# A change to a kernel

A Trainium2 kernel in Tile. Each change is traced through the code before it is run; then its result is given, and at the end why.

## The inputs

The reference program's inputs, by name, type and shape:

~~~text
x: float32 [64, 32, 256]
ctx_512: float32 [64, 257, 128]
L0_xattn_Wq: float32 [256, 1024]
L0_xattn_Wk: float32 [128, 1024]
L0_xattn_Wv: float32 [128, 1024]
L0_xattn_Wo: float32 [1024, 256]
L0_xattn_bo: float32 [256]
L0_attn_Wq: float32 [256, 256]
L0_attn_bq: float32 [256]
L0_attn_Wk: float32 [256, 256]
L0_attn_bk: float32 [256]
L0_attn_Wv: float32 [256, 256]
L0_attn_bv: float32 [256]
L0_attn_Wo: float32 [256, 256]
L0_attn_bo: float32 [256]
L0_attn_nrope_freq: float32 [1]
L0_ffn_Wr: float32 [8, 256]
L0_ffn_br: float32 [8]
L0_ffn_Wl1: float32 [8, 256, 1024]
L0_ffn_bl1: float32 [8, 1024]
L0_ffn_Wl2: float32 [8, 512, 256]
L0_ffn_bl2: float32 [8, 256]
L0_ffn_biases_N: float32 [8]
~~~

## The kernel

This version passes the check below. Parts that the changes do not touch are left out, as marked.

~~~python
import math
from contextlib import ExitStack
import concourse.bass as bass
import concourse.tile as tile
from concourse import mybir
from concourse.masks import make_identity
from concourse._compat import with_exitstack
FP = mybir.dt.float32
U32 = mybir.dt.uint32
AF = mybir.ActivationFunctionType
ALU = mybir.AluOpType
AX = mybir.AxisListType
PSUM = bass.MemoryType.PSUM
# ... lines 14 to 18 left out
P = 128
D = 256
TOK = 2048
NT = TOK // P
SEQ = 32
# ... lines 24 to 26 left out
MC = 2
ML = MC * P
XH = 16
HD = 64
AH = 4
NE = 8
HID = 512
# ... lines 34 to 36 left out
B1 = 4 * HID
W1LEN = B1 + 8
W2LEN = 5 * D
WBUF = 3
EARLY = 12
# ... lines 42 to 47 stand in the diff
SDT_L = (BASE - MIN_L * BASE) * 2.0
ANGLE = 2.0 * math.pi / (SEQ - 1)
QK_SCALE = HD**-0.5
Q4 = 4
@with_exitstack
# ... lines 53 to 75 left out
):
    nc = tc.nc
    ctx.enter_context(tc.manual_schedule(engines={SP, PE}))
    const = ctx.enter_context(tc.tile_pool(name="const", bufs=1))
    def load(dst, src):
        nc.sync.dma_start(out=dst, in_=src)
    def later(dst, src):
        nc.gpsimd.dma_start(out=dst, in_=src)
    ident = const.tile([P, P], FP, name="ident")
# ... lines 85 to 91 left out
    xbo_bc = const.tile([P, D], FP, name="xbo_bc")
    last_sb = const.tile([P, NB], FP, name="last_sb")
    awqkv_sb = const.tile([P, 2, 3 * D], FP, name="awqkv_sb")
    awo_sb = const.tile([P, 2, D], FP, name="awo_sb")
    abqkv_bc = const.tile([P, 3 * D], FP, name="abqkv_bc")
    abo_bc = const.tile([P, D], FP, name="abo_bc")
# ... lines 98 to 101 left out
    cos = const.tile([P, 1, 16], FP, name="cos")
    sin = const.tile([P, 1, 16], FP, name="sin")
# ... lines 104 to 119 left out
    xp_ = ctx.enter_context(tc.tile_pool(name="xs", bufs=6))
# ... lines 121 to 123 left out
    qp = scoring.enter_context(tc.tile_pool(name="q", bufs=2, side="right"))
# ... lines 125 to 128 left out
    class Table:
# ... lines 130 to 135 left out
        def formed(self, pool, n, done, name):
# ... lines 137 to 168 left out
            _, begin = over_blocks(ALU.mult, past, nb.to_broadcast(wide), "begin")
# ... lines 170 to 181 left out
            if done:
                _, many = over_blocks(ALU.mult, self.mine, count.to_broadcast(wide), "many")
                _, gone = over_blocks(ALU.mult, self.mine, done.done.to_broadcast(wide), "gone")
# ... lines 185 to 198 left out
            def differ(a, b, part):
                lo, hi = eb[:, a : b - 1, 0], eb[:, a + 1 : b, 0]
                dst = self.other[:, a + 1 : b]
                if part:
                    lo, hi = eb[:, a:b, 0], eb[:, a:b, 0]
                    lo = lo.rearrange("p (q j) -> p q j", j=part)[:, :, :-1]
                    hi = hi.rearrange("p (q j) -> p q j", j=part)[:, :, 1:]
                    dst = self.other[:, a:b].rearrange("p (q j) -> p q j", j=part)[:, :, 1:]
# ... lines 207 to 224 left out
            if done:
                place = small([n], "place")
# ... lines 227 to 251 left out
    with attn:
        ps_g = attn.enter_context(tc.tile_pool(name="ps_g", bufs=4, space=PSUM))
        vp = attn.enter_context(tc.tile_pool(name="v", bufs=2))
        ptp = attn.enter_context(tc.tile_pool(name="pt", bufs=2))
        t2p = attn.enter_context(tc.tile_pool(name="t2", bufs=2))
        wk = attn.enter_context(tc.tile_pool(name="wk", bufs=2))
        w1 = attn.enter_context(tc.tile_pool(name="w1", bufs=1))
        sm = attn.enter_context(tc.tile_pool(name="sm", bufs=4))
        xs, kvs = {}, {}
        def load_x(t):
            xs[t] = xp_.tile([P, D], FP, tag="x", name=f"x{t}")
# ... lines 263 to 274 left out
        load(wq_sb[:, :, : XH * HD // 2], wq_v[:, :, : XH * HD // 2])
        load(wk_sb, xwk_t.rearrange("(c p) k -> p c k", p=P))
        load(wq_sb[:, :, XH * HD // 2 :], wq_v[:, :, XH * HD // 2 :])
# ... lines 278 to 285 left out
        load(xbo_bc, xbo.partition_broadcast(P))
        load(awqkv_sb, awqkv.rearrange("(c p) k -> p c k", p=P))
        load(abqkv_bc, abqkv.partition_broadcast(P))
        def gtile(shape, name):
# ... lines 290 to 301 stand in the diff
        def normed(t, name, xn=None):
            if (name, t) not in moments:
                moments_of(t, name)
            mv, rstd = moments.pop((name, t))
            if xn is None:
# ... lines 307 to 317 stand in the diff
            normed_q[t] = normed(t, "q")
        def q_turn(t):
            xqT[t] = q0.tile([P, 2, P], FP, tag="xqT", name=f"xqT{t}")
            transposed(xqT[t], normed_q.pop(t), 2, f"q{t}")
            q1[t] = q0.tile([P, XH // 2, P], FP, tag="q1", name=f"q1{t}")
            queries[t] = qp.tile([P, Q4, XH, SEQ], FP, tag="q", name=f"q{t}")
        def q_first(t, half):
            pq = gtile([P, 4, P], f"pq{t}_{half}")
            for i in range(4):
                c = 4 * half + i
                for k in range(2):
                    nc.tensor.matmul(
                        pq[:, i, :],
# ... lines 331 to 336 left out
        def q_products(t, half):
            pq = [gtile([P, 4, P], f"pk{t}_{half}_{r}") for r in range(2)]
# ... lines 339 to 349 left out
        def q_copies(t, half, pq, both=False):
            for r in range(2):
                dst = queries[t].rearrange("p b (c r) n -> p r c b n", r=2)
                copy = nc.vector.tensor_copy if both and r else nc.scalar.copy
# ... lines 354 to 357 left out
        def q_second(t, half, both=False):
            q_copies(t, half, q_products(t, half), both)
        probs, sums, turned, moved = {}, {}, {}, {}
# ... lines 361 to 364 left out
        def products(s, half):
# ... lines 366 to 369 left out
            if s % 2 == 0 and half == 0:
                turned[s // 2] = ptp.tile([P, Q4, 2, MC, P], FP, tag="pt", name=f"pt{s}")
# ... lines 372 to 394 left out
        def turn_one(s, half, i):
            t, b = divmod(s, Q4)
            pt = turned[s // 2][:, :, s % 2].rearrange("p q c (g n) -> p g c q n", n=SEQ)
# ... lines 398 to 402 left out
        def move(k, shared=False, apart=False):
            moved[k] = t2p.tile([P, Q4, 2, MC, P], FP, tag="t2", name=f"t2_{k}")
            src = turned.pop(k)
# ... lines 406 to 422 left out
        def ended(t):
# ... lines 424 to 426 left out
            diag = bass.AP(
# ... lines 428 to 434 left out
            load(inv_d[t].rearrange("h (k n) -> (h k) n", n=SEQ), ends[t][:, Q4, :])
        def load_scales(t, load=load):
            scales[t] = w1.tile([P, 2, XH * SEQ], FP, tag="scale", name=f"scale{t}")
            for r in range(2):
                load(
                    scales[t][r * HD : (r + 1) * HD],
                    inv_d[t]
                    .rearrange("(c r) x -> r c x", r=2)[r, :, : XH * SEQ]
                    .partition_broadcast(HD),
                )
        def load_last(t, load=load):
            for h4 in range(Q4):
                load(
                    u_ring[t % 3][h4 * 32 : h4 * 32 + 16, :],
                    u_last[h4, 16 * t : 16 * t + 16, :],
# ... lines 450 to 471 stand in the diff
        def v_products(t, par):
            if par == 0:
                values[t] = w1.tile([P, XH // 2, P], FP, tag="vT", name=f"vT{t}")
            pv = gtile([P, Q4, P], f"pv{t}_{par}")
            for g in range(Q4):
                for r in range(2):
                    h = Q4 * g + 2 * par + r
                    nc.tensor.matmul(
                        pv[r * HD : (r + 1) * HD, g, :],
                        wv_sb[:, h * HD : (h + 1) * HD],
                        mixed[t][:, h, :, :].rearrange("p b n -> p (b n)"),
                        start=True,
                        stop=True,
                    )
            return pv
        def v_scaled(t, par, pv):
            nc.vector.tensor_tensor(
                values[t].rearrange("p (g c) (b n) -> p c g b n", c=2, n=SEQ)[:, par],
                pv.rearrange("p g (b n) -> p g b n", n=SEQ),
                scales[t][:, par, :].rearrange("p (b g n) -> p g b n", g=Q4, n=SEQ),
                ALU.mult,
            )
        def biased(t, name, bias):
            xb = wk.tile([P, D], FP, tag="xb", name=f"{name}xb{t}")
            nc.gpsimd.tensor_tensor(xb, xs[t], bias, ALU.add)
            return xb
        def x_out(t, xb=None):
            x_summed(t, x_products(t), xb or biased(t, "", xbo_bc))
        def x_products(t):
            po = gtile([P, D], f"po{t}")
            for c in (0, 2, 4, 6, 1, 3, 5, 7):
                nc.tensor.matmul(
                    po, values[t][:, c, :], wo_sb[:, c, :], start=(c == 0), stop=False
                )
            nc.tensor.matmul(
                po,
                ends[t][:, :Q4, :].rearrange("p b n -> p (b n)"),
                u_ring[t % 3],
                start=False,
                stop=True,
            )
            return po
        def x_summed(t, po, xb):
            nc.vector.tensor_tensor(xs[t], po, xb, ALU.add)
        diag = [w1.tile([P, AH, P], FP, tag=f"diag{i}", name=f"diag{i}") for i in range(2)]
        for d in diag:
            nc.gpsimd.memset(d, 0.0)
        sa = {}
# ... lines 520 to 551 stand in the diff
        def a_soft(t, among_scores=False):
            qkT = sa[t]["qkT"]
            pr = wk.tile([P, AH, SEQ], FP, tag="apr", name=f"apr{t}")
            nmx = sm.tile([P, 2, 2], FP, tag="amx", name=f"amx{t}")
            asum = sm.tile([P, AH, 1], FP, tag="asums", name=f"asums{t}")
            tiles = []
            if among_scores:
                both = ps_s.tile([P, 2, 512], FP, tag="s", name=f"pss{t}")
            for par in range(2):
                if among_scores:
                    pss = both[:, par, : 2 * SEQ].rearrange("p (h n) -> p h n", n=SEQ)
                else:
                    pss = gtile([P, 2, SEQ], f"pss{t}_{par}")
                tiles.append(pss)
                r = par * HD
                for hh in range(2):
                    for b in range(4):
                        nc.tensor.matmul(
                            pss[b * SEQ : (b + 1) * SEQ, hh, :],
                            qkT[r : r + HD, hh, b * SEQ : (b + 1) * SEQ],
                            qkT[r : r + HD, 2 + hh, b * SEQ : (b + 1) * SEQ],
                            start=True,
                            stop=True,
                        )
# ... lines 576 to 581 stand in the diff
                    nc.scalar.activation(
                        pr[:, a, :], tiles[par][:, hh, :], AF.Exp,
                        bias=nmx[:, par, hh : hh + 1], accum_out=asum[:, a, :],
                    )
            yield
            inv = sm.tile([P, AH, 1], FP, tag="ainv", name=f"ainv{t}")
            nc.vector.reciprocal(inv, asum)
            nc.vector.tensor_tensor(pr, pr, inv.to_broadcast([P, AH, SEQ]), ALU.mult)
            yield
            dg = diag[t % 2]
            for b in range(4):
# ... lines 593 to 619 stand in the diff
                load(out[t * P : (t + 1) * P, :], xs[t])
            r_rows(t)
        def r_rows(t):
            xr = wk.tile([P, RW], FP, tag="xr", name=f"xr{t}")
            normed(t, "r", xr[:, 0:D])
            nc.gpsimd.tensor_copy(xr[:, RW - 1 : RW], token[:, t : t + 1])
            rt[t] = {"xr": xr}
        def r_choose(t):
            for _ in r_chosen(t):
                pass
        def r_chosen(t):
            xr = rt[t]["xr"]
            sc = sm.tile([P, NE], FP, tag="rsc", name=f"rsc{t}")
            for e in range(NE):
                part = w1.tile([P, D], FP, tag="part", name=f"part{t}_{e}")
# ... lines 635 to 655 left out
            half = sm.tile([P, 1], FP, tag="rsum", name=f"rsum{t}")
# ... lines 657 to 665 left out
        def r_place(t):
            for _ in r_placed(t):
                pass
        def r_placed(t):
            xr, two, both = rt[t]["xr"], rt[t]["two"], rt[t]["both"]
            pk = gtile([P, NE], f"pkk{t}")
            nc.tensor.matmul(pk, before, both, start=True, stop=False)
            nc.tensor.matmul(pk, ones, seen, start=False, stop=True)
            yield
            at = sm.tile([P, 1, NE], FP, tag="rat", name=f"rat{t}")
            nc.vector.tensor_tensor(at[:, 0, :], pk, region[:, 0, :], ALU.add)
            nc.vector.tensor_tensor(seen, seen, both, ALU.add)
            nc.vector.tensor_tensor(two, two, at.to_broadcast([P, 2, NE]), ALU.mult)
            yield
            slot = sm.tile([P, 2], FP, tag="rslot", name=f"rslot{t}")
            nc.vector.tensor_reduce(slot, two, AX.X, ALU.add)
            slots = sm.tile([P, 2], U32, tag="rslots", name=f"rslots{t}")
            nc.vector.tensor_copy(slots, slot)
            yield
            for k in range(2):
                if k:
                    yield
                nc.gpsimd.indirect_dma_start(
                    out=routed[:, :],
                    out_offset=bass.IndirectOffsetOnAxis(ap=slots[:, k : k + 1], axis=0),
                    in_=xr,
                    in_offset=None,
                )
            rt.pop(t), sa.pop(t)
# ... lines 695 to 794 left out
                us = w1.tile([P, 2, D], FP, tag=("qkv", "qkT")[r], name=f"us{g2}_{r}")
# ... lines 796 to 817 left out
        NS = 4 * NT
        def has(t):
            return 0 <= t < NT
        with tc.manual_schedule(engines={DVE, ACT, POOL}):
# ... lines 822 to 906 left out
            x_out(0)
            ended(1)
            turn(7, 1)
            a_norm(0)
            move(3)
            mix(4)
        made, buffers, pools = [], [], {}
# ... lines 914 to 920 stand in the diff
                if into is None:
                    into = xp.tile([P, RW], FP, tag="xg", bufs=EARLY - 4, name=f"xg{self.name}")
                self.xg = into
                at = self.table.number(0, self.i, NE * CAP - P)
                load(self.xg, routed[bass.ds(at, P), :])
            def weights(self, k):
                if k == 0:
                    self.which = self.table.number(1, self.i, NE - 1)
                    self.fresh = self.table.number(2, self.i, 1)
                nc.sync.dma_start(
                    out=buffers[self.buffer][k],
                    in_=(wall1, wall2)[k][bass.ds(self.which * P, P), :],
                    cond=self.fresh > 0,
                )
            def bank(self, shape, tag, name):
                if self.psum is None:
                    return gtile(shape, f"{name}{self.name}")
                return self.psum.tile(
                    shape, FP, tag=tag, bufs=2 if tag == "y" else 1, name=f"{name}{self.name}"
                )
            def part(self, pool, shape, tag, lo, bufs=None):
                if self.place is not None:
                    a = self.place[:, lo : lo + math.prod(shape)]
# ... lines 944 to 954 stand in the diff
                nc.vector.tensor_tensor(gates, xg[:, D : D + NE], tb.mine[:, i, :], ALU.mult)
                nc.vector.tensor_reduce(tb.gate[:, i : i + 1], gates, AX.X, ALU.add)
                if tb.valid is None:
                    nc.vector.tensor_copy(tb.to[:, i : i + 1], xg[:, RW - 1 : RW])
                else:
                    nc.vector.scalar_tensor_tensor(
                        tb.to[:, i : i + 1], xg[:, RW - 1 : RW], tb.valid[:, i : i + 1],
                        tb.spare[:, i : i + 1], ALU.mult, ALU.add,
                    )
            def first_products(self, half):
                w = buffers[self.buffer][0]
                self.h = self.bank([P, 4, P], "ab"[half], f"p{half}_")
                for j in range(4):
                    for k in range(2):
                        lo = k * 2 * HID + (half * 4 + j) * P
                        nc.tensor.matmul(
                            self.h[:, j, :], w[:, lo : lo + P], self.xT[:, k, :],
                            start=(k == 0), stop=(k == 1),
                        )
            def activated(self, half):
                w = buffers[self.buffer][0]
                if half == 0:
                    self.sa = self.part("gp", [4, P], "sa", D)
                    for j in range(4):
                        nc.scalar.activation(
                            self.sa[:, j, :], self.h[:, j, :], AF.Silu,
                            bias=w[:, B1 + j : B1 + j + 1],
                        )
                else:
                    self.g = self.part("gp", [4, P], "g", 3 * D)
                    for j in range(4):
                        nc.vector.scalar_tensor_tensor(
                            self.g[:, j, :], self.h[:, j, :], w[:, B1 + 4 + j : B1 + 5 + j],
                            self.sa[:, j, :], ALU.add, ALU.mult,
                        )
                    self.gated()
# ... lines 991 to 997 stand in the diff
                    nc.scalar.activation(
                        self.sa[:, j, :], self.h[:, j, :], AF.Tanh,
                        bias=self.b[:, j : j + 1], scale=0.5,
                    )
                self.h0 = self.h
            def joined(self):
                w = buffers[self.buffer][0]
                nc.vector.tensor_scalar(self.sa, self.sa, 0.5, 0.5, ALU.mult, ALU.add)
                for j in range(4):
                    nc.vector.scalar_tensor_tensor(
                        self.sa[:, j, :], self.h0[:, j, :], w[:, B1 + j : B1 + j + 1],
# ... lines 1009 to 1014 stand in the diff
                w = buffers[self.buffer][1]
                self.py = self.bank([P, D], "y", "py")
                for j in range(4):
                    nc.tensor.matmul(
# ... lines 1019 to 1043 stand in the diff
            both = q0.tile([P, W1LEN + W2LEN], FP, tag="big", name="wbuf0")
            buffers.append((both[:, :W1LEN], both[:, W1LEN:]))
            order = ((0, 0), (0, 1), (1, 0), (2, 0), (0, 2), (1, 1), (2, 1), (0, 3), (1, 2))
            order += ((2, 2), (1, 3), (2, 3))
            blocks = [Block(early, q * (EARLY // WBUF) + j, q, None) for q, j in order]
            rows = q0.tile([P, 3, RW], FP, tag="q1", name="rows")
            blocks[0].gathered(q0.tile([P, RW], FP, tag="xqT", name="row0"))
            blocks[0].weights(0)
            blocks[0].weights(1)
# ... lines 1053 to 1055 left out
        def tile_of(T):
            z, a, o, n = T - 3, T - 2, T - 1, T + 1
            s = Q4 * T
            def do(step, t, *more):
                return step(t, *more) if has(t) else None
            def step(pieces, k=1):
                for _ in range(k):
                    if pieces:
                        next(pieces, None)
            def table():
# ... lines 1066 to 1069 left out
            lone = T == NT - 1
            if lone:
                block, follower = first_blocks[:2]
                block.place = qp.tile([P, Q4, XH, SEQ], FP, tag="q", name="place0").rearrange(
# ... lines 1074 to 1101 left out
            choice = do(r_chosen, z)
# ... lines 1103 to 1131 left out
            step(choice)
            a_heads(a)
# ... lines 1134 to 1136 left out
            if lone:
                block.second_products()
            soft = a_soft(a, True)
            step(soft)
            step(choice, 2)
            step(soft)
            turn_one(s + 2, 0, 0)
            step(choice)
            table()
            turn_one(s + 2, 0, 1)
# ... lines 1147 to 1153 stand in the diff
            products(s + 2, 1)
            exponentials(s + 2, 1)
            table()
            do(load_values, n)
            if T == NT - 2:
                first_blocks.extend(first_expert(begun[0]))
            xb = biased(o, "", xbo_bc)
            products(s + 3, 0)
            pk = do(q_products, n, 1)
            pv = [v_products(o, 0), v_products(o, 1)]
            step(soft)
            table()
            step(soft)
# ... lines 1167 to 1169 left out
            v_scaled(o, 0, pv[0])
            turn_one(s + 2, 1, 1)
            v_scaled(o, 1, pv[1])
            a_mix(a)
            scores(s + 3, 1)
            place = do(r_placed, z)
            step(place)
            po = x_products(o)
            turn_one(s + 3, 0, 0)
            step(place)
            turn_one(s + 3, 0, 1)
            step(place)
# ... lines 1182 to 1188 stand in the diff
            ended(T)
            left = move(s // 2 + 1, False, lone)
            do(q_norm, n + 1)
            x_summed(o, po, xb)
            mix(s)
            a_norm(o)
            if T < NT - 2:
# ... lines 1196 to 1204 stand in the diff
        early = begun[0]
        scoring.close()
        soon = ExitStack()
        with_tables = soon.enter_context(tc.tile_pool(name="tb", bufs=1, side="right"))
        wp = soon.enter_context(tc.tile_pool(name="w", bufs=1, side="right", reuse_waits="tile"))
        xp = soon.enter_context(tc.tile_pool(name="xp", bufs=3, side="right", reuse_waits="tile"))
        gp = soon.enter_context(tc.tile_pool(name="gp", bufs=2, side="right", reuse_waits="tile"))
        ps_e = soon.enter_context(tc.tile_pool(name="ps_e", bufs=1, space=PSUM, side="right"))
        buffers += [
# ... lines 1214 to 1216 left out
            )
            for i in range(1, WBUF)
        ]
        def steps(todo, k):
# ... lines 1221 to 1354 stand in the diff
        wp2 = ctx.enter_context(tc.tile_pool(name="w2", bufs=1, reuse_waits="tile"))
        ps_f = ctx.enter_context(tc.tile_pool(name="ps_f", bufs=1, space=PSUM))
        buffers += [
            (
                wp2.tile([P, W1LEN], FP, name=f"w1buf{WBUF + i}"),
                wp2.tile([P, W2LEN], FP, name=f"w2buf{WBUF + i}"),
# ... lines 1361 to 1363 left out
        banks = (ps_e, ps_f)
        third = (SURE + 2) // 3
        sure = [
            Block(final, q * third + j, WBUF + q, banks[(3 * j + q) % 2])
# ... lines 1368 to 1370 left out
        ]
        rest = [
            Block(final, i, (i - SURE) % WBUF, banks[i % 2]) for i in range(SURE, MOST)
        ]
# ... lines 1375 to 1387 stand in the diff
        while next(pieces) < EARLY - 2:
            pass
        first_blocks += sure
        loaded, used = False, None
        for k in pieces:
            if k == EARLY + 2 and not loaded:
                loaded = True
                for b in rest[:WBUF]:
                    b.weights(0)
                    b.weights(1)
            if k == EARLY + SURE - 4 and used is None:
                used = nc.values_load(
                    final.used[0:1, 0:1],
# ... lines 1401 to 1428 left out
def kernel(**inputs):
# ... lines 1430 to 1461 left out
    arrays, args = {}, []
    for name, v in laid.items():
        v = np.ascontiguousarray(v)
        arrays[f"in_{name}"] = v
        args.append(
            nc.dram_tensor(
# ... lines 1468 to 1470 left out
    args.append(nc.dram_tensor("out_x", (TOK + P, D), FP, kind="ExternalOutput").ap())
# ... lines 1472 to 1475 left out
~~~

## The check

Each version is built for the chip and then run in the instruction-level simulator with its race detector on. The run must end, and the outputs must be finite and agree with the reference within bounds. A version can fail by a data race, a semaphore race, a deadlock, NaN or inf, wrong values, a read of memory that it has not written, or a refusal by the build. The simulator fills memory that was never written with NaN and refuses most reads of bytes that still belong to an earlier tile. Tile gives a tile its slot at its first write; tiles of one tag take their slots in the order in which the code first writes them, while other ready work may be reordered; a deadlock over slots is found when the kernel is built. The race detector takes semaphore waits and drains, with what follows from them, as order. Queue order serves between TensorE's matmuls and transposes, except in the row-tile case below; on another engine it does not order a compute instruction's write after an earlier compute instruction's read, whatever the distance. It also counts as data races, when nothing orders them, two engines on one PSUM bank and 32-partition quadrant, reads included; two matmuls from different row tiles of one tiling mode into one bank and quadrant; and two Pool instructions in which different Q7 cores both read or both write the same 16 partitions, the cores being counted from each operand's start partition. A wait on an engine's compute instruction covers its earlier compute instructions. Most reads of SBUF or PSUM bytes last written under another tensor's name are refused, padding included.

## Change 1, to the kernel above

~~~diff
--- before.py
+++ after.py
@@ -42,6 +42,8 @@
 EARLY_TILE = 9
 SURE = 34 - EARLY
 MOST = NBK - EARLY
+DRAIN = (
+)
 EPS = 1e-5
 BASE = 10000.0
 MIN_L = 1.0 - 17 / 100.0
@@ -290,12 +292,15 @@
             return ps_g.tile(shape, FP, tag="g", name=name)
         moments = {}
         def moments_of(t, name):
+            at_once(moments_in_pieces(t, name))
+        def moments_in_pieces(t, name):
             st = sm.tile([P, 6], FP, tag="st", name=f"st{name}{t}")
             mv = sm.tile([P, 2], FP, tag="mv", name=f"mv{name}{t}")
             nc.vector.bn_stats(st, xs[t])
             nc.vector.bn_aggr(mv, st)
             ve = sm.tile([P, 1], FP, tag="ve", name=f"ve{name}{t}")
             nc.vector.tensor_scalar(ve, mv[:, 1:2], EPS, None, ALU.add)
+            yield
             rstd = sm.tile([P, 1], FP, tag="rstd", name=f"rstd{name}{t}")
             nc.gpsimd.tensor_tensor(rstd, ve, minus_half, ALU.pow)
             moments[name, t] = mv, rstd
@@ -307,11 +312,97 @@
                 xn = w1.tile([P, D], FP, tag="xn" + name, name=f"xn{name}{t}")
             nc.vector.tensor_scalar(xn, xs[t], mv[:, 0:1], rstd, ALU.subtract, ALU.mult)
             return xn
-        def transposed(dst, src, n, name):
-            pt = gtile([P, n, P], f"tr{name}")
-            for k in range(n):
-                nc.tensor.transpose(pt[:, k, :], src[:, k * P : (k + 1) * P], ident)
-            nc.scalar.copy(dst, pt)
+        def at_once(pieces):
+            for _ in pieces:
+                pass
+        def transposed(*args):
+            at_once(in_pieces.transposed(*args))
+        class in_pieces:
+            def transposed(dst, src, n, name):
+                pt = gtile([P, n, P], f"tr{name}")
+                for k in range(n):
+                    nc.tensor.transpose(pt[:, k, :], src[:, k * P : (k + 1) * P], ident)
+                yield
+                nc.scalar.copy(dst, pt)
+                yield
+            def mix(s):
+                t, b = divmod(s, Q4)
+                if b == 0:
+                    mixed[t] = w1.tile([P, XH, Q4, SEQ], FP, tag="cT", name=f"cT{t}")
+                pa = gtile([P, XH * SEQ], f"pa{s}")
+                for c in range(MC):
+                    nc.tensor.matmul(
+                        pa,
+                        kvs[t][1][:, b, c, :],
+                        moved[s // 2][:, :, s % 2, c, :],
+                        start=(c == 0),
+                        stop=(c == MC - 1),
+                    )
+                yield
+                nc.scalar.copy(
+                    mixed[t][:, :, b, :].rearrange("p (g q) n -> p q g n", q=Q4),
+                    pa.rearrange("p (q g n) -> p q g n", q=Q4, n=SEQ),
+                )
+                yield
+            def a_turn(t):
+                sa[t]["xT"] = w1.tile([P, 2, P], FP, tag="xaT", name=f"xaT{t}")
+                yield from in_pieces.transposed(sa[t]["xT"], sa[t]["xn"], 2, f"s{t}")
+            def a_qkv(t):
+                xaT = sa[t]["xT"]
+                qkv = sa[t]["qkv"] = w1.tile([P, 3 * D], FP, tag="qkv", name=f"qkv{t}")
+                parts = []
+                for lo, hi in ((0, 512), (512, 768)):
+                    pq = gtile([P, hi - lo], f"pqkv{t}_{lo}")
+                    for k in range(2):
+                        nc.tensor.matmul(
+                            pq, xaT[:, k, :], awqkv_sb[:, k, lo:hi], start=(k == 0), stop=(k == 1)
+                        )
+                    parts.append((lo, hi, pq))
+                yield
+                for lo, hi, pq in parts:
+                    nc.vector.tensor_tensor(qkv[:, lo:hi], pq, abqkv_bc[:, lo:hi], ALU.add)
+                yield
+                heads = qkv[:, : 2 * D].rearrange("p (h d) -> p h d", d=HD)
+                x1, x2 = heads[:, :, 32:48], heads[:, :, 48:64]
+                cb, sb = cos.to_broadcast([P, 2 * AH, 16]), sin.to_broadcast([P, 2 * AH, 16])
+                x1s = w1.tile([P, 2 * AH, 16], FP, tag="x1s", name=f"x1s{t}")
+                x2s = w1.tile([P, 2 * AH, 16], FP, tag="x2s", name=f"x2s{t}")
+                nc.gpsimd.tensor_tensor(x2s, x2, sb, ALU.mult)
+                nc.gpsimd.tensor_tensor(x1s, x1, sb, ALU.mult)
+                nc.gpsimd.tensor_tensor(x1, x1, cb, ALU.mult)
+                nc.gpsimd.tensor_tensor(x2, x2, cb, ALU.mult)
+                nc.gpsimd.tensor_tensor(x1, x1, x2s, ALU.subtract)
+                nc.gpsimd.tensor_tensor(x2, x2, x1s, ALU.add)
+                yield
+            def a_heads(t):
+                qkT = sa[t]["qkT"] = w1.tile([P, 4, P], FP, tag="qkT", name=f"qkT{t}")
+                yield from in_pieces.transposed(qkT, sa[t]["qkv"], 4, f"qk{t}")
+            def a_mix(t):
+                pot = gtile([P, 2, P], f"pot{t}")
+                dg, qkv = diag[t % 2], sa[t]["qkv"]
+                for h in range(AH):
+                    par, hh = h % 2, h // 2
+                    nc.tensor.matmul(
+                        pot[par * HD : (par + 1) * HD, hh, :],
+                        qkv[:, 2 * D + h * HD : 2 * D + (h + 1) * HD],
+                        dg[:, par * 2 + hh, :],
+                        start=True,
+                        stop=True,
+                    )
+                yield
+                sa[t]["oT"] = w1.tile([P, 2, P], FP, tag="oT", name=f"oT{t}")
+                nc.scalar.copy(sa[t]["oT"], pot)
+                yield
+            def a_out(t, xb):
+                oT = sa[t]["oT"]
+                po = gtile([P, D], f"apo{t}")
+                for k in range(2):
+                    nc.tensor.matmul(
+                        po, oT[:, k, :], awo_sb[:, k, :], start=(k == 0), stop=(k == 1)
+                    )
+                yield
+                nc.vector.tensor_tensor(xs[t], po, xb, ALU.add)
+                yield
         xqT, q1, queries = {}, {}, {}
         normed_q = {}
         def q_norm(t):
@@ -450,22 +541,7 @@
                 )
         mixed = {}
         def mix(s):
-            t, b = divmod(s, Q4)
-            if b == 0:
-                mixed[t] = w1.tile([P, XH, Q4, SEQ], FP, tag="cT", name=f"cT{t}")
-            pa = gtile([P, XH * SEQ], f"pa{s}")
-            for c in range(MC):
-                nc.tensor.matmul(
-                    pa,
-                    kvs[t][1][:, b, c, :],
-                    moved[s // 2][:, :, s % 2, c, :],
-                    start=(c == 0),
-                    stop=(c == MC - 1),
-                )
-            nc.scalar.copy(
-                mixed[t][:, :, b, :].rearrange("p (g q) n -> p q g n", q=Q4),
-                pa.rearrange("p (q g n) -> p q g n", q=Q4, n=SEQ),
-            )
+            at_once(in_pieces.mix(s))
         values = {}
         def v_heads(t, par):
             v_scaled(t, par, v_products(t, par))
@@ -520,32 +596,11 @@
         def a_norm(t):
             sa[t] = {"xn": normed(t, "s")}
         def a_turn(t):
-            sa[t]["xT"] = w1.tile([P, 2, P], FP, tag="xaT", name=f"xaT{t}")
-            transposed(sa[t]["xT"], sa[t]["xn"], 2, f"s{t}")
+            at_once(in_pieces.a_turn(t))
         def a_qkv(t):
-            xaT = sa[t]["xT"]
-            qkv = sa[t]["qkv"] = w1.tile([P, 3 * D], FP, tag="qkv", name=f"qkv{t}")
-            for lo, hi in ((0, 512), (512, 768)):
-                pq = gtile([P, hi - lo], f"pqkv{t}_{lo}")
-                for k in range(2):
-                    nc.tensor.matmul(
-                        pq, xaT[:, k, :], awqkv_sb[:, k, lo:hi], start=(k == 0), stop=(k == 1)
-                    )
-                nc.vector.tensor_tensor(qkv[:, lo:hi], pq, abqkv_bc[:, lo:hi], ALU.add)
-            heads = qkv[:, : 2 * D].rearrange("p (h d) -> p h d", d=HD)
-            x1, x2 = heads[:, :, 32:48], heads[:, :, 48:64]
-            cb, sb = cos.to_broadcast([P, 2 * AH, 16]), sin.to_broadcast([P, 2 * AH, 16])
-            x1s = w1.tile([P, 2 * AH, 16], FP, tag="x1s", name=f"x1s{t}")
-            x2s = w1.tile([P, 2 * AH, 16], FP, tag="x2s", name=f"x2s{t}")
-            nc.gpsimd.tensor_tensor(x2s, x2, sb, ALU.mult)
-            nc.gpsimd.tensor_tensor(x1s, x1, sb, ALU.mult)
-            nc.gpsimd.tensor_tensor(x1, x1, cb, ALU.mult)
-            nc.gpsimd.tensor_tensor(x2, x2, cb, ALU.mult)
-            nc.gpsimd.tensor_tensor(x1, x1, x2s, ALU.subtract)
-            nc.gpsimd.tensor_tensor(x2, x2, x1s, ALU.add)
+            at_once(in_pieces.a_qkv(t))
         def a_heads(t):
-            qkT = sa[t]["qkT"] = w1.tile([P, 4, P], FP, tag="qkT", name=f"qkT{t}")
-            transposed(qkT, sa[t]["qkv"], 4, f"qk{t}")
+            at_once(in_pieces.a_heads(t))
         def a_scores(t):
             for _ in a_soft(t):
                 pass
@@ -576,6 +631,8 @@
             yield
             for par in range(2):
                 nc.vector.tensor_reduce(nmx[:, par, :], tiles[par], AX.X, ALU.max, negate=True)
+            if not among_scores:
+                yield
             for par in range(2):
                 for hh in range(2):
                     a = 2 * par + hh
@@ -593,27 +650,9 @@
                 r = slice(b * SEQ, (b + 1) * SEQ)
                 nc.vector.transpose(dg[r, :, r], pr[r, :, :])
         def a_mix(t):
-            pot = gtile([P, 2, P], f"pot{t}")
-            dg, qkv = diag[t % 2], sa[t]["qkv"]
-            for h in range(AH):
-                par, hh = h % 2, h // 2
-                nc.tensor.matmul(
-                    pot[par * HD : (par + 1) * HD, hh, :],
-                    qkv[:, 2 * D + h * HD : 2 * D + (h + 1) * HD],
-                    dg[:, par * 2 + hh, :],
-                    start=True,
-                    stop=True,
-                )
-            sa[t]["oT"] = w1.tile([P, 2, P], FP, tag="oT", name=f"oT{t}")
-            nc.scalar.copy(sa[t]["oT"], pot)
-        def a_out(t, xb=None):
-            oT = sa[t]["oT"]
-            if xb is None:
-                xb = biased(t, "a", abo_bc)
-            po = gtile([P, D], f"apo{t}")
-            for k in range(2):
-                nc.tensor.matmul(po, oT[:, k, :], awo_sb[:, k, :], start=(k == 0), stop=(k == 1))
-            nc.vector.tensor_tensor(xs[t], po, xb, ALU.add)
+            at_once(in_pieces.a_mix(t))
+        def a_out(t):
+            at_once(in_pieces.a_out(t, biased(t, "a", abo_bc)))
         rt = {}
         def r_norm(t, store=True):
             if store:
@@ -914,7 +953,7 @@
         class Block:
             def __init__(self, table, i, buffer, psum):
                 self.table, self.i, self.buffer, self.psum = table, i, buffer, psum
-                self.place = None
+                self.place, self.bends = None, False
                 self.name = f"{len(made)}"
                 made.append(self)
             def gathered(self, into=None):
@@ -944,11 +983,15 @@
                     return a.rearrange("p (j n) -> p j n", n=shape[1]) if len(shape) > 1 else a
                 return pools[pool].tile([P] + shape, FP, tag=tag, bufs=bufs, name=f"{tag}{self.name}")
             def prepared(self):
-                pt = self.bank([P, 2, P], "y", "pxT")
+                self.turned()
+                self.copied()
+            def turned(self):
+                self.pt = self.bank([P, 2, P], "y", "pxT")
                 for k in range(2):
-                    nc.tensor.transpose(pt[:, k, :], self.xg[:, k * P : (k + 1) * P], ident)
+                    nc.tensor.transpose(self.pt[:, k, :], self.xg[:, k * P : (k + 1) * P], ident)
+            def copied(self):
                 self.xT = self.part("xp", [2, P], "bxT", 0)
-                nc.scalar.copy(self.xT, pt)
+                nc.scalar.copy(self.xT, self.pt)
             def gated(self):
                 tb, i, xg = self.table, self.i, self.xg
                 gates = self.part("xp", [NE], "gates", 6 * D)
@@ -991,7 +1034,9 @@
             def halved(self):
                 self.b = self.part("gp", [4], "hb", 7 * D)
                 b = buffers[self.buffer][0][:, B1 : B1 + 4]
-                nc.gpsimd.tensor_scalar(self.b, b, 0.5, None, ALU.mult)
+                (nc.gpsimd if self.place is not None else nc.vector).tensor_scalar(
+                    self.b, b, 0.5, None, ALU.mult
+                )
             def bent(self):
                 self.sa = self.part("gp", [4, P], "sa", D)
                 for j in range(4):
@@ -1009,6 +1054,12 @@
                         self.sa[:, j, :], ALU.add, ALU.mult,
                     )
             def hidden(self, half):
+                if half == 0 and self.bends:
+                    self.halved()
+                    self.first_products(0)
+                    self.bent()
+                    self.joined()
+                    return
                 self.first_products(half)
                 self.activated(half)
             def second_products(self):
@@ -1019,25 +1070,31 @@
                         self.py, self.g[:, j, :], w[:, j * D : (j + 1) * D],
                         start=(j == 0), stop=(j == 3),
                     )
+            def biased(self, engine):
+                tb, i, w = self.table, self.i, buffers[self.buffer][1]
+                self.y = self.part("gp", [D], "y", 5 * D, bufs=4)
+                engine.tensor_scalar(
+                    self.y, w[:, 4 * D : 5 * D], tb.gate[:, i : i + 1], None, ALU.mult
+                )
             def scattered(self):
                 tb, i, w = self.table, self.i, buffers[self.buffer][1]
-                y = self.part("gp", [D], "y", 5 * D, bufs=4)
-                nc.vector.tensor_scalar(
-                    y, w[:, 4 * D : 5 * D], tb.gate[:, i : i + 1], None, ALU.mult
-                )
                 nc.vector.scalar_tensor_tensor(
-                    y, self.py, tb.gate[:, i : i + 1], y, ALU.mult, ALU.add
-                )
+                    self.y, self.py, tb.gate[:, i : i + 1], self.y, ALU.mult, ALU.add
+                )
+            def sent(self):
+                tb, i = self.table, self.i
                 nc.gpsimd.indirect_dma_start(
                     out=out[:, :],
                     out_offset=bass.IndirectOffsetOnAxis(ap=tb.to[:, i : i + 1], axis=0),
-                    in_=y,
+                    in_=self.y,
                     in_offset=None,
                     compute_op=ALU.add,
                 )
             def combined(self):
                 self.second_products()
+                self.biased(nc.vector)
                 self.scattered()
+                self.sent()
         def first_expert(early):
             for _ in early.pieces:
                 pass
@@ -1147,7 +1204,9 @@
             step(choice)
             do(q_copies, n, 0, pk)
             if lone:
+                block.biased(nc.vector)
                 block.scattered()
+                block.sent()
                 follower.weights(1)
             mix(s - 1)
             do(moments_of, n + 1, "q")
@@ -1182,7 +1241,7 @@
             turn_one(s + 3, 1, 0)
             table()
             turn_one(s + 3, 1, 1)
-            if T < NT - 2:
+            if T != NT - 2:
                 step(place)
             else:
                 held.append(place)
@@ -1196,9 +1255,11 @@
                 step(place)
             for dst, src in left:
                 later(dst, src)
+            if lone:
+                lately.extend((biased(T - 2, "a", abo_bc), place))
             if T == EARLY_TILE + 3:
                 begun.append(Table(tbe, EARLY, None, "te"))
-        begun, first_blocks, held = [], [], []
+        begun, first_blocks, held, lately = [], [], [], []
         ctx.enter_context(tc.manual_schedule(engines={DVE, ACT, POOL}))
         for T in range(2, NT):
             tile_of(T)
@@ -1221,134 +1282,118 @@
             def follower(k):
                 return next((c for c in todo[k + 1 :] if c.buffer == todo[k].buffer), None)
             begin = k
-            todo[k].prepared()
+            todo[k].turned()
+            yield k
+            todo[k].copied()
             yield k
             while k < len(todo):
-                todo[k].hidden(0)
+                b = todo[k]
+                b.first_products(0)
                 yield k
-                todo[k].hidden(1)
+                if b.bends:
+                    b.halved()
+                    b.bent()
+                    yield k
+                    b.joined()
+                else:
+                    b.activated(0)
+                yield k
+                b.first_products(1)
+                yield k
                 if k + 1 < len(todo):
-                    todo[k + 1].prepared()
+                    todo[k + 1].turned()
+                    yield k
+                b.activated(1)
                 after = follower(k)
                 if after:
                     if after.table.done is None:
                         after.gathered()
                     after.weights(0)
                 yield k
+                if k + 1 < len(todo):
+                    todo[k + 1].copied()
+                    yield k
                 if k > begin:
-                    todo[k - 1].combined()
-                    before_it = follower(k - 1)
-                    if before_it:
-                        before_it.weights(1)
+                    a = todo[k - 1]
+                    a.second_products()
+                    yield k
+                    a.biased(nc.gpsimd if a.table.valid is None else nc.vector)
+                    yield k
+                    a.scattered()
+                    after = follower(k - 1)
+                    if after:
+                        after.weights(1)
+                    yield k
+                    a.sent()
                     yield k
                 k += 1
         pools.update(xp=xp, gp=gp)
         L = NT - 1
-        xb = biased(L - 2, "a", abo_bc)
-        waiting = held.pop()
+        for b in first_blocks[1:]:
+            b.psum = ps_e
+        for b in first_blocks[1:3]:
+            b.bends = True
+        for b in first_blocks[2:4]:
+            b.weights(0)
+            b.weights(1)
+        def attended(t):
+            yield from in_pieces.a_turn(t)
+            yield from in_pieces.a_qkv(t)
+            yield from in_pieces.a_heads(t)
+            yield from a_soft(t)
+            yield
+            yield from in_pieces.a_mix(t)
+            xb = biased(t, "a", abo_bc)
+            yield
+            yield from sent_on(t, xb)
+        def sent_on(t, xb):
+            yield from in_pieces.a_out(t, xb)
+            yield from moments_in_pieces(t, "r")
+            yield
+            r_rows(t)
+            yield
+            yield from r_chosen(t)
+            yield
+            yield from r_placed(t)
+            yield
+        def scored(t):
+            for s in range(NS - 3, NS):
+                yield from in_pieces.mix(s)
+            xb = biased(t, "", xbo_bc)
+            yield
+            for par in range(2):
+                pv = v_products(t, par)
+                yield
+                v_scaled(t, par, pv)
+                yield
+            po = x_products(t)
+            yield
+            x_summed(t, po, xb)
+            yield
+            yield from moments_in_pieces(t, "s")
+            yield
+            a_norm(t)
+            yield
+            yield from attended(t)
+        xb, waiting = lately
         next(waiting, None)
         load_scales(L, later)
         load_last(L, later)
-        for b in first_blocks[1:]:
-            b.psum = ps_e
-        for b in first_blocks[2:4]:
-            b.weights(0)
-            b.weights(1)
         for b in first_blocks[4:]:
             b.gathered()
         pieces = steps(first_blocks, 1)
         final = Table(with_tables, MOST, early, "tf")
-        def fill(n=1):
-            for _ in range(n):
-                next(pieces, None)
-        def step(of, n=1):
-            for _ in range(n):
-                next(of, None)
-        fill(2)
-        step(waiting)
-        a_turn(L - 1)
-        fill()
-        a_qkv(L - 1)
-        a_out(L - 2, xb)
-        mix(NS - 3)
-        r_norm(L - 2, False)
-        choice = r_chosen(L - 2)
-        step(choice)
-        fill()
-        step(choice, 2)
-        mix(NS - 2)
-        step(choice)
-        mix(NS - 1)
-        a_heads(L - 1)
-        step(choice)
-        fill()
-        soft = a_soft(L - 1)
-        step(soft)
-        pv = [v_products(L, 0), v_products(L, 1)]
-        xb = biased(L, "", xbo_bc)
-        step(soft)
-        step(choice, 2)
-        v_scaled(L, 0, pv[0])
-        step(soft, 2)
-        v_scaled(L, 1, pv[1])
-        axb = biased(L - 1, "a", abo_bc)
-        fill()
-        a_mix(L - 1)
-        step(choice, 2)
-        x_out(L, xb)
-        a_norm(L)
-        step(choice, 2)
-        a_out(L - 1, axb)
-        r_norm(L - 1, False)
-        step(choice, 9)
-        fill()
-        choice = r_chosen(L - 1)
-        step(choice, 2)
-        fill()
-        a_turn(L)
-        r_place(L - 2)
-        step(choice, 2)
-        fill()
-        a_qkv(L)
-        step(choice, 2)
-        fill()
-        step(choice, 2)
-        fill()
-        step(choice, 3)
-        fill()
-        step(choice, 9)
-        a_heads(L)
-        fill()
-        soft = a_soft(L)
-        step(soft)
-        place = r_placed(L - 1)
-        step(place)
-        step(soft)
-        step(place, 9)
-        step(soft, 9)
-        fill()
-        fill()
-        a_mix(L)
-        fill()
-        a_out(L)
-        r_norm(L, False)
-        choice = r_chosen(L)
-        step(choice)
-        fill()
-        step(choice, 3)
-        fill()
-        step(choice, 4)
-        fill()
-        step(choice, 2)
-        fill()
-        step(choice, 2)
-        fill()
-        step(choice, 9)
-        fill()
-        r_place(L)
-        for k, _ in enumerate(final.pieces):
-            if k in (3, 6, 9):
-                fill()
+        threads = {
+            "f": pieces,
+            "a": sent_on(L - 2, xb),
+            "b": attended(L - 1),
+            "c": scored(L),
+            "t": final.pieces,
+        }
+        for name in DRAIN:
+            next(threads[name], None)
+        for name in "abct":
+            at_once(threads[name])
         for t in range(L - 2, NT):
             later(out[t * P : (t + 1) * P, :], xs[t])
     with soon:
@@ -1375,13 +1420,13 @@
         sure[0].gathered()
         sure[0].weights(0)
         sure[0].weights(1)
-        next(pieces)
-        next(pieces)
+        for _ in range(6):
+            next(pieces)
         for b in sure[1:WBUF]:
             b.gathered()
         sure[1].weights(0)
         sure[1].weights(1)
-        for _ in range(3):
+        for _ in range(9):
             next(pieces)
         sure[2].weights(0)
         sure[2].weights(1)
~~~

### Trace

1. The diff, in order.
 - `DRAIN = ( )` is an empty tuple.
 - `moments_of` wraps the generator `moments_in_pieces` (tags st, mv, ve, rstd).
 - `in_pieces` holds generators for transposed, mix, a_turn, a_qkv, a_heads, a_mix and a_out (tags g, cT, xaT, qkv, x1s, x2s, qkT, oT). Both qkv products now precede both adds.
 - `a_soft` has one more yield when not among scores. `a_out` takes xb.
 - Block: `bends`, `turned`/`copied`, `halved` on DVE when unplaced, and `scattered` split into `biased`, `scattered`, `sent`.
 - Tile 15: `T != NT - 2` steps place, and `lately` receives xb and place.
 - `steps` yields in finer pieces, with Pool `biased` for early blocks.
 - The tail of attention becomes five threads, driven by DRAIN and then by `at_once` for "abct".
 - The expert part takes 6 and 9 pieces in place of 2 and 3.

2. Is the place generator still complete? `r_placed` needs five nexts: products, sums, slots, scatter 0, scatter 1 with the pops. At T=15 it gets three, plus one from `if T != NT - 2`, plus `next(waiting, None)`: five. At T=14 it is held after three, as before. The held one's consumer is in left-out lines. Formerly `held.pop()` at the end took T=15's own entry, which is no longer appended, so the counts match.

3. Does `xb` moved into tile 15 read the right xs? `biased(13)` reads xs[13], which `x_summed(o)` wrote in tile 14. The wk tag xb has two slots. xb14 is consumed by `x_summed(14)` before this tile is written, and a_out(13) consumes this one before `biased(14)` and `biased(15)` pass it by. Closed.

4. Do the threads work in the order a, b, c, t? a: a_out(13), r_rows, choose, place. b: a_turn(14) reads the xn of `a_norm(o)` at T=15, then runs through to r_placed(14). c: mix(61..63), v, x_out, a_norm(15), attended(15). `seen` is advanced for 12, 13, 14, 15 in turn. t: the final table comes after the last count. The w1 tags (qkv, xaT, xns) have one slot each, and each tile is used up before the next is written.

5. PSUM in `a_qkv`: two g tiles are open at once out of four; `a_soft` opens two as well. In `scored`, pv 0 is consumed before pv 1 is written. No slot cycle arises here. ps_e holds a, b and two y, four banks, beside the four of ps_g.

6. Operands: `biased(nc.gpsimd)` reads w, gate and y, all in SBUF. The `halved` output on DVE is SBUF. `scattered` reads a single PSUM input, py, on DVE. `self.y` is written by biased before scattered in steps, in combined and in the lone tile. Legal.

7. Who advances "f"? `for name in DRAIN` makes no trips. `for name in "abct"` omits f. So `pieces = steps(first_blocks, 1)` has issued nothing when `with soon:` is entered. The removed code had called `fill` 23 times before its final-table loop (2+1+1+1+1 and so on) and three times more in it, about 26 pieces. The old generator gave one piece, then two for block 1, then three per block, so it stood near block 9.

8. What do the next lines need? `for b in first_blocks[4:]: b.gathered()` takes eight tiles of xp tag xg, and `bufs=EARLY - 4` is 8. All slots are full: blocks 4 to 11. Then `sure[0].gathered()` takes a ninth with `into` None, so it needs block 4's slot. Its write is `load(self.xg, ...)`, which is `nc.sync.dma_start`.

9. Who are block 4's readers? `turned()` (PE) and `gated()` (DVE, inside `activated(1)`). All are issued by `pieces`. In the old code these had long been issued and the slot could be freed. Now they are issued only after `sure[0].gathered()`. The question is whether SP can still reach what they need.

10. Block 4's buffer: order is (0,0),(0,1),(1,0),(2,0),(0,2), so block 4 uses buffer 0 and follows block 1. Its `weights(0)` is issued as `after.weights(0)` following block 1's `activated(1)`, and its `weights(1)` after block 1's scattered at k=2. Both are `nc.sync.dma_start`. Before the six `next(pieces)` come `sure[0].gathered()`, `weights(0)`, `weights(1)` on the same SP. `manual_schedule(engines={SP, PE})`, entered on ctx, keeps SP in the written order.

11. The cycle: SP's load of sure[0].xg waits for block 4's last read, in `gated()`. DVE reaches that only after block 4's `activated(0)` and the first half of `activated(1)`, which need `first_products`, which read `buffers[0][0]` filled by block 4's `weights(0)`. That DMA stands behind the waiting load on SP. Could buffer 0 already hold these weights? Whatever it holds, block 4's conditional DMA is an ordered write that the matmul must wait for. Could SP overlap them? The Trainium skill says that a DMA's semaphore waits are done on the issuing sequencer before dispatch, so a later DMA on SP cannot pass.

12. Do the left-out lines open a way out? The lines left out nearby end the buffers list and the `sure` list. The hunk from the pieces through `with soon:` is printed in full, and no line there advances f. The cycle is independent of timing.

13. Remaining places: the following loads of sure[1] and sure[2] need the slots of blocks 5 and 6, in the same bind. `while next(pieces) < EARLY - 2` is itself fine here.

14. Weighing: the attention threads and the split blocks close. The one fault is certain on every schedule: a ninth xg tile is loaded on SP ahead of the weights that its slot's holder needs. The forecast is a slot deadlock found when the kernel is built.

Verdict before the run: it deadlocks (chance of passing: 5 in 100).

### Result

The version deadlocked.

~~~text
DeadlockException: Deadlock detected!
Tile xg12_6862 (needed by I-6866, InstDMACopy from kernel.py::83) is waiting for a slot of tag 'xg' of pool 'xp' (bufs=8); all of that tag's slots are held by xg10_6363, xg11_6368, xg4_6333, xg5_6338, xg6_6343, xg7_6348, xg8_6353, xg9_6358.
If the tiles on a line above must be live at the same time, raise bufs= for their tag or give some of them another tag.
  line 1517, in kernel: with tile.TileContext(nc) as tc:
~~~

## Trying a fix

Steps 7 to 11 found it: `xg12_6862` is the tile of `sure[0].gathered()`, I-6866 its load, and the eight holders, `xg4_6333` to `xg11_6368`, are blocks 4 to 11, unread because the empty `DRAIN` never names f. The removed calls make 22 + 3 pieces, not 26.

~~~diff
--- before.py
+++ after.py
@@ -44,4 +44,5 @@
 MOST = NBK - EARLY
 DRAIN = (
+    "faaa" * 20 + "fbbb" * 30 + "fccc" * 32
 )
 EPS = 1e-5
~~~

82 f pieces end after block 9's first half, where the old 25 ended. Blocks 4 to 6 are then read before the three new loads. The 15 printed pieces and one of the while loop reach piece 98, short of 104, which needs `sure` in the list. Threads a, b and c likely exhaust in turn, while f uses its own pools. A left-out length or a second fault hidden in the threads remains the risk. Chance of passing: 80 in 100.

The patched version passed the check.

The pass confirms that 82 f pieces before `with soon:` cure the slot deadlock; the patched version was not run on a chip. That a, b and c exhaust in turn rests on left-out lines of `r_chosen`, and no run tested it alone. The string gives up, in the written order, any interleaving of those threads with one another and of t with f. A counted advance of `pieces` before `with soon:` should also free the slots, though no run tried it.

## Why change 1 failed

One rule decides: a slot is freed only by its holder's last use, and SP keeps the written order that `manual_schedule(engines={SP, PE})` gives it, so a load must not wait there for work whose own weights are loaded behind it. The rule comes from the code. Before the change, the `fill` calls kept the block generator ahead of that load.

On a chip. The build stops while the instructions are being ordered, so no program exists and nothing reaches a chip.

The trace in hindsight. The forecast was right, by the real cause. Steps 8 to 11 decided it, with the finding in step 7 that nothing advances f.

Step 7 is false in its counts. "had called `fill` 23 times": there were 21 calls, giving 22 pieces, before the table loop. "about 26 pieces": with up to three more in that loop, 25. Its place "near block 9" still holds. Step 6 is loose too: `biased` reads the weights buffer and the gate and only writes y, though all three are in SBUF as it says.

Steps 2 and 12 touched left-out lines, without resting the verdict on them. The deadlock settles the doubt whether anything unseen freed a slot before `xg12`. Steps 3 to 6 were not tested by a run of the failing version. The patched version passed with the split pieces and with threads a, b and c meant to run one after another, which agrees with those steps for that order but tests no finer interleaving.

To carry over. When a hand-written interleaving is replaced by threads driven from a schedule, check that each generator is advanced far enough, by the schedule or by the final drain, before later code asks for a slot that its pending work still holds. Count the live tiles of that tag against `bufs`.
